# A change to a kernel

A Trainium2 kernel in Tile. Each change is traced through the code before it is run; then its result is given, and at the end why.

## The kernel

This version passes the check below. Parts that the changes do not touch are left out, as marked.

~~~python
# ... lines 1 to 3 stand in the diff
import concourse.tile as tile
from concourse import mybir
from concourse._compat import with_exitstack
F32 = mybir.dt.float32
I32 = mybir.dt.int32
AF = mybir.ActivationFunctionType
ALU = mybir.AluOpType
P = 128
C = 192
H = 56
W = 56
T = H * W
CH = 224
NCH = T // CH
WCOLS = 448
SHIFT = 2 * W
NEG_INF = -1e38
EPS = 1e-5
NLAYERS = 3
TABLES = "natural_log_exp_and_others"
L = 448
NL = T // L
FCOLS = 640
GCOLS = 576
# ... lines 28 to 37 left out
def general_path(ctx: ExitStack, tc: tile.TileContext, x, wproj, wconv, wconst, ones, vecs, out):
    nc = tc.nc
    V, S, G, PE = nc.vector, nc.scalar, nc.gpsimd, nc.tensor
    npairs = x.shape[0] // 2
    const = ctx.enter_context(tc.tile_pool(name="const", bufs=1))
    big = ctx.enter_context(tc.tile_pool(name="big", bufs=3))
    work = ctx.enter_context(tc.tile_pool(name="work", bufs=20))
    half = ctx.enter_context(tc.tile_pool(name="half", bufs=4))
    small = ctx.enter_context(tc.tile_pool(name="small", bufs=2))
    psum = ctx.enter_context(tc.tile_pool(name="psum", bufs=3, space=bass.MemoryType.PSUM))
    psvar = ctx.enter_context(tc.tile_pool(name="psvar", bufs=1, space=bass.MemoryType.PSUM))
    AC = slice(0, 3, 2)
    ngen = [0]
    def name(s):
        ngen[0] += 1
        return f"{s}_{ngen[0]}"
# ... lines 54 to 56 left out
        return psum.tile([P, 3, 256], F32, tag="ps", name=name(s))
# ... lines 58 to 67 left out
        xt = big.tile([P, 3, T], F32, tag="big", name=name("x"))
# ... lines 69 to 76 left out
    gmat = const.tile([P, WCOLS], F32, tag="gmat", name="gmat")
    cmat = const.tile([P, WCOLS], F32, tag="cmat", name="cmat")
# ... lines 79 to 96 left out
    def project(ps, terms, n):
        last = len(terms) - 1
        for j in (0, 2):
            rows = slice(0, 64) if j == 0 else slice(64, P)
            for i, (w, r) in enumerate(terms):
                PE.matmul(ps[:, j, :n], w[:, 0:P], r(slice(0, P), j), start=(i == 0), stop=False)
                PE.matmul(ps[:, j, :n], w[rows, C : C + P], r(rows, 1), start=False, stop=(i == last))
            if j == 0:
                for i, (w, r) in enumerate(terms):
                    PE.matmul(ps[:, 1, :n], w[:, C + P : WCOLS], r(slice(0, P), 1), start=(i == 0), stop=False)
                    PE.matmul(ps[0:64, 1, :n], w[:, P:C], r(slice(0, P), 0), start=False, stop=(i == last))
                    PE.matmul(ps[64:P, 1, :n], w[:, P:C], r(slice(0, P), 2), start=False, stop=(i == last))
    def of(t):
        return lambda rows, j: t[rows, j, :]
# ... lines 111 to 119 left out
        wo = wsb[l][3]
        bt = small.tile([P, 3, 1], F32, tag="s3", name=name("lnb"))
# ... lines 122 to 124 left out
        ps = pstile("pswob")
        project(ps, [(wo, of(bt))], 1)
        wob = const.tile([P, 2], F32, tag=f"wob{l}", name=f"wob{l}")
# ... lines 128 to 143 left out
    params = [layer_params(l) for l in range(NLAYERS)]
    conv_inv, conv_bias = conv_params()
    def new_stats():
        return small.tile([P, 3, NCH, 6], F32, tag="stats", name=name("stats"))
# ... lines 148 to 150 left out
    def group_norm(stats):
        mv = small.tile([P, 3, 2], F32, tag="mv", name=name("mv"))
        for j in range(3):
            V.bn_aggr(mv[:, j, :], stats[:, j, :, :].rearrange("p c s -> p (c s)"))
        ps = pstile("psgm")
        project(ps, [(gmat, lambda rows, j: mv[rows, j, 0:1])], 1)
        nm = small.tile([P, 3, 1], F32, tag="nm", name=name("nm"))
        V.tensor_scalar(nm, ps[:, :, 0:1], -1.0, None, ALU.mult)
        t = small.tile([P, 3, 1], F32, tag="gt", name=name("gt"))
        V.tensor_add(t, mv[:, :, 0:1], nm)
        V.tensor_mul(t, t, t)
        V.tensor_add(t, t, mv[:, :, 1:2])
        ps = pstile("psgv")
        project(ps, [(gmat, of(t))], 1)
        rstd = small.tile([P, 3, 1], F32, tag="rstd", name=name("rstd"))
        tc.keep_in_program_order(S.activation(rstd, ps[:, :, 0:1], AF.Sqrt, bias=eps))
        V.reciprocal(rstd, rstd)
        return nm, rstd
# ... lines 169 to 174 left out
        todo = []
# ... lines 176 to 179 left out
        for step in range(len(todo) + max(lag for _, lag in stages)):
# ... lines 181 to 184 left out
        w, nw, u, _ = prm
# ... lines 186 to 191 left out
        def scan(s, key, init, data0, data1, op0, op1):
            t = wtile(key, CH + 1)
            if s.prev is None:
                G.memset(t[:, :, first : first + 1], init)
                start = t[:, :, first : first + 1]
            else:
                start = getattr(s.prev, key)[:, :, last : last + 1]
                G.tensor_copy(t[:, :, first : first + 1], start)
            for j in range(3):
                V.tensor_tensor_scan(
                    t[:, j, after][:, order], data0(j), data1[:, j, :][:, order], start[:, j, :], op0, op1
                )
            setattr(s, key, t)
# ... lines 205 to 222 left out
            v_ps = pstile("vps")
# ... lines 224 to 227 left out
            s.den = wtile("den")
# ... lines 229 to 247 left out
        _, _, _, wob = prm = params[l]
        wk, wv, wr, wo = wsb[l]
        nm, rstd = group_norm(stats)
# ... lines 251 to 253 left out
        new = new_stats()
# ... lines 255 to 257 left out
            kps = pstile("kps")
            project(kps, [(wk, of(s.xn))], CH)
            S.activation(k[:, :, s.cols], kps[:, :, :CH], AF.Copy)
        weights, sums, inverse, minus_y = wkv_stages(prm, k, wv, True)
# ... lines 262 to 270 left out
            rps = pstile("rps")
            project(rps, [(wr, of(s.xn))], CH)
            s.sg = wtile("sg")
# ... lines 274 to 281 left out
        weights, sums, inverse, minus_y = wkv_stages(prm, k, wv, False)
# ... lines 283 to 292 left out
            sq = wtile("sq")
            G.tensor_mul(sq, s.hc, s.hc)
            vp = psvar.tile([P, 2, 512], F32, tag="var", name=name("var"))
# ... lines 296 to 309 left out
            ops = pstile("ops")
# ... lines 311 to 326 left out
    def graph_conv(pr, xt, xn, nm, rstd):
        for c in range(NCH):
            normalize(xn[:, :, c * CH : (c + 1) * CH], xt, c, nm, rstd)
        for c in range(NCH):
            lo = c * CH
            cols = slice(lo, lo + CH)
            m, ml = wtile("m"), wtile("ml")
# ... lines 334 to 345 left out
            ps = pstile("cv")
            project(ps, [(wcx, lambda rows, j: xn[rows, j, cols]), (wcj, of(m))], CH)
            g = wtile("g")
            def gelu(js, i):
                S.activation(
                    g[:, js, :], ps[:, js, :CH], AF.Gelu,
                    bias=conv_bias[:, i : i + 1], scale=conv_inv[:, i : i + 1],
# ... lines 353 to 358 left out
    for pr in range(npairs):
        xt = x_cur
        stats = new_stats()
        for c in range(NCH):
            chunk_stats(stats, xt, c)
        for l in range(NLAYERS):
            stats = wkv_layer(l, xt, stats)
        nm, rstd = group_norm(stats)
        xn = big.tile([P, 3, T], F32, tag="big", name=name("xn"))
        if pr + 1 < npairs:
            x_cur = load_x(pr + 1)
        graph_conv(pr, xt, xn, nm, rstd)
@with_exitstack
def fast_path(ctx: ExitStack, tc: tile.TileContext, flag, x, wproj, wfold, wcfold, wconst, wgroup, sums, picks, vecs, out):
    nc = tc.nc
    V, S, G, PE = nc.vector, nc.scalar, nc.gpsimd, nc.tensor
    npairs = x.shape[0] // 2
    const = ctx.enter_context(tc.tile_pool(name="fconst", bufs=1))
# ... lines 377 to 387 stand in the diff
        ngen[0] += 1
        return f"{s}_{ngen[0]}"
# ... lines 390 to 400 stand in the diff
        return small.tile([P, 3, n], F32, tag=s, name=name(s))
    def by_channel(fn):
        fn(AC, 0)
        fn(slice(1, 2), 1)
# ... lines 405 to 411 stand in the diff
            nc.sync.dma_start(s.t[:, 0, :], x[b0, 0:P, cols])
            nc.sync.dma_start(s.t[LO, 1, :], x[b0, P:C, cols])
            nc.sync.dma_start(s.t[HI, 1, :], x[b1, P:C, cols])
            nc.sync.dma_start(s.t[:, 2, :], x[b1, 0:P, cols])
        else:
            nc.sync.dma_start(s.t, run.src[c])
        return s
    vec = const.tile([P, NVEC, 2], F32, tag="vec", name="fvec")
    nc.scalar.dma_start(vec, vecs)
    gmat = const.tile([P, GCOLS], F32, tag="gmat", name="fgmat")
    nc.scalar.dma_start(gmat, wgroup)
    ones = const.tile([P, 3, 32], F32, tag="sums", name="fsums")
    nc.scalar.dma_start(ones, sums)
    pick = const.tile([P, 3, P], F32, tag="picks", name="fpicks")
# ... lines 426 to 435 left out
    def packed(w):
        return lambda j, k: {
            (0, 0): w[:, 0:P], (2, 0): w[:, 0:P],
            (0, 1): w[LO, C : C + P], (2, 1): w[HI, C : C + P],
            (1, 1): w[:, C + P : WCOLS], (1, 0): w[:, P:C], (1, 2): w[:, P:C],
        }[j, k]
    def folded(w):
        return lambda j, k: {
            (0, 0): w[:, 0:P], (2, 0): w[:, C : C + P],
            (0, 1): w[LO, 2 * C : 2 * C + P], (2, 1): w[HI, 2 * C : 2 * C + P],
            (1, 1): w[:, 2 * C + P : FCOLS], (1, 0): w[:, P:C], (1, 2): w[:, C + P : 2 * C],
        }[j, k]
    def full_rows(w):
        return lambda j, k: {
            (0, 0): w[:, 0:P], (2, 0): w[:, 0:P],
# ... lines 451 to 475 stand in the diff
        return lambda rows, j: t[rows, j, :]
    NCHK = 3 * NL + 12
    ok = const.tile([P, NCHK], F32, tag="ok", name="fok")
    G.memset(ok, 1.0)
    limit = const.tile([P, NCHK], F32, tag="limit", name="flimit")
    G.memset(limit[:, 0 : 3 * NL + 3], SUM_MAX)
    G.memset(limit[:, 3 * NL + 3 : 3 * NL + 9], -EDGE_MIN)
    G.memset(limit[:, 3 * NL + 9 : NCHK], 0.0)
    def require(cols, value, bound, op):
        t = small.tile([P, cols.stop - cols.start], F32, tag=f"t{cols.stop - cols.start}", name=name("req"))
# ... lines 486 to 492 left out
    def layer_params(l):
# ... lines 494 to 500 left out
        S.activation(dec, w, AF.Exp, scale=-1.0)
        for j in range(3):
            S.activation(edge[:, j, :], w[:, column(j)], AF.Exp, scale=-float(T))
            S.activation(grow[:, j, :], w[:, column(j)], AF.Exp, scale=float(T))
        G.tensor_scalar(edge, edge, -1.0, None, ALU.mult)
        uw = small.tile([P, 2], F32, tag="p2", name=name("uw"))
        V.tensor_sub(uw, vec[:, b + U_, :], w)
        require(slice(0, 2), uw, UW_MIN, ALU.is_ge)
        require(slice(0, 2), uw, UW_MAX, ALU.is_le)
        S.activation(cc, uw, AF.Exp)
        V.tensor_scalar(cc, cc, -1.0, None, ALU.add)
        wo = wos[l]
        bt = stile("lnb")
# ... lines 514 to 520 stand in the diff
        V.tensor_scalar(wo[:, 0:C], wo[:, 0:C], vec[:, b + GAMMA_, 0:1], None, ALU.mult)
        V.tensor_scalar(wo[:, C:WCOLS], wo[:, C:WCOLS], vec[:, b + GAMMA_, 1:2], None, ALU.mult)
        rest = small.tile([P, C], F32, tag="rest", name=name("rest"))
        V.tensor_copy(rest[:, 0:P], wo[:, C : C + P])
# ... lines 525 to 531 stand in the diff
        V.tensor_copy(wo[HI, C + P + 64 : WCOLS], ps[1][HI, P:C])
        return dec, cc, edge, grow, wob, packed(wo)
    def conv_params():
        inv = const.tile([P, 2], F32, tag="inv", name="finv")
        cb = const.tile([P, 2], F32, tag="cb", name="fcb")
        tmp = const.tile([P, 2], F32, tag="cbt", name="fcbt")
        S.activation(inv, vec[:, BNV, :], AF.Sqrt, bias=eps)
# ... lines 539 to 544 left out
    conv_inv, conv_bias = conv_params()
    cslot = Slot("cmat")
    cmat = cslot.t[:, 0, :]
    nc.scalar.dma_start(cmat, wconst[1])
# ... lines 549 to 596 stand in the diff
            run.weights = kv, None
        else:
            nc.sync.dma_start(kv, wfold[run.l, :, 0:2, :])
# ... lines 600 to 634 stand in the diff
            )
        return s
    def save(run, key, s, col):
        run.carry[key] = stile("c" + key)
        if key == "q":
            S.activation(run.carry[key], s.t[:, :, col : col + 1], AF.Copy)
        else:
            G.tensor_copy(run.carry[key], s.t[:, :, col : col + 1])
    def bonus(run, dst, e, state):
# ... lines 644 to 688 stand in the diff
        den.give()
        if c in (0, NL - 1):
            edge, grow = params[run.l][2:4]
            chk = run.chk[:, 3 * NL : 3 * NL + 9].rearrange("p (k j o) -> p k j o", k=3, o=1)
            col = 0 if c == 0 else L - 1
# ... lines 694 to 762 stand in the diff
        chunk_stats(run.new, xs.t, c, h.t)
# ... lines 764 to 818 stand in the diff
        nc.sync.dma_start(out[b0, 0:P, cols], g.t[:, 0, :])
        nc.sync.dma_start(out[b0, P:C, cols], g.t[LO, 1, :])
        nc.sync.dma_start(out[b1, P:C, cols], g.t[HI, 1, :])
        nc.sync.dma_start(out[b1, 0:P, cols], g.t[:, 2, :])
# ... lines 823 to 932 stand in the diff
    PE.matmul(ps[0:32, 0:1], ones[:, 0, :], least, start=True, stop=True)
    V.tensor_scalar(flag, ps[0:1, 0:1], (P - 0.5) / C, None, ALU.is_lt)
def kernel_body(tc: tile.TileContext, x, wproj, wconv, wconst, ones, vecs, wfold, wcfold, wgroup, sums, picks, out):
    with tc.tile_pool(name="flag", bufs=1) as pool:
# ... lines 937 to 939 left out
        with tc.If(again > 0):
            general_path(tc, x, wproj, wconv, wconst, ones, vecs, out)
# ... lines 942 to 960 left out
def _lay_out(inputs):
# ... lines 962 to 978 left out
    ones = np.full((P, P), 1.0 / C, np.float32)
# ... lines 980 to 985 left out
def kernel(**inputs):
# ... lines 987 to 991 left out
    for key, a in _lay_out(inputs).items():
        a = np.ascontiguousarray(a)
        arrays[f"in_{key}_dram"] = a
        args.append(nc.dram_tensor(f"in_{key}_dram", a.shape, mybir.dt.from_np(a.dtype), kind="ExternalInput").ap())
    args.append(nc.dram_tensor("out_0_dram", (shape[0], C, T), F32, kind="ExternalOutput").ap())
# ... lines 997 to 1000 left out
~~~

## The check

Each version is built for the chip and then run in the instruction-level simulator with its race detector on. The run must end, and the outputs must be finite and agree with the reference within bounds. A version can fail by a data race, a semaphore race, a deadlock, NaN or inf, wrong values, a read of memory that it has not written, or a refusal by the build. The simulator fills memory that was never written with NaN and refuses most reads of bytes that still belong to an earlier tile. Tile gives a tile its slot at its first write; tiles of one tag take their slots in the order in which the code first writes them, while other ready work may be reordered; a deadlock over slots is found when the kernel is built. The race detector takes semaphore waits and drains, with what follows from them, as order. Queue order serves between TensorE's matmuls and transposes, except in the row-tile case below; on another engine it does not order a compute instruction's write after an earlier compute instruction's read, whatever the distance. It also counts as data races, when nothing orders them, two engines on one PSUM bank and 32-partition quadrant, reads included; two matmuls from different row tiles of one tiling mode into one bank and quadrant; and two Pool instructions in which different Q7 cores both read or both write the same 16 partitions, the cores being counted from each operand's start partition. A wait on an engine's compute instruction covers its earlier compute instructions. Most reads of SBUF or PSUM bytes last written under another tensor's name are refused, padding included.

## Change 1, to the kernel above

~~~diff
--- before.py
+++ after.py
@@ -1,3 +1,4 @@
+STEP=[0];LIVE=[];PEAK=[0]
 from contextlib import ExitStack
 import numpy as np
 import concourse.bass as bass
@@ -377,11 +378,12 @@
     wpool = ctx.enter_context(tc.tile_pool(name="fweights", bufs=2))
     keep = ctx.enter_context(tc.tile_pool(name="fkeep", bufs=1))
     row = ctx.enter_context(tc.tile_pool(name="frow", bufs=2))
-    small = ctx.enter_context(tc.tile_pool(name="fsmall", bufs=3))
+    small = ctx.enter_context(tc.tile_pool(name="fsmall", bufs=4))
     dram = ctx.enter_context(tc.tile_pool(name="fdram", bufs=1, space=bass.MemoryType.DRAM))
     psum = ctx.enter_context(tc.tile_pool(name="fpsum", bufs=7, space=bass.MemoryType.PSUM))
     psconst = ctx.enter_context(tc.tile_pool(name="fpsconst", bufs=1, space=bass.MemoryType.PSUM))
     AC = slice(0, 3, 2)
+    ORDER = (0, 2, 1)
     LO, HI = slice(0, 64), slice(64, P)
     ngen = [0]
     def name(s):
@@ -390,11 +392,13 @@
     free = [f"slot{i}" for i in range(NSLOTS)]
     class Slot:
         def __init__(self, what):
+            LIVE.append(what); PEAK[0]=max(PEAK[0],len(LIVE)); self.what=what
+            if not free: print('LIVE',sorted(LIVE), STEP); raise SystemExit
             self.tag = free.pop(0)
             self.full = keep.tile([P, 3, L + 2], F32, tag=self.tag, name=name(what))
             self.t = self.full[:, :, 0:L]
         def give(self):
-            free.append(self.tag)
+            free.append(self.tag); LIVE.remove(self.what)
     def bank(s):
         return psum.tile([P, 512], F32, tag="ps", name=name(s))
     def stile(s, n=1):
@@ -405,7 +409,7 @@
     def column(j):
         return slice(j % 2, j % 2 + 1)
     def load_chunk(run, c):
-        s = Slot("x")
+        s = Slot(f"x{run.pr}.{run.l}.{c}")
         if run.l == 0:
             b0, b1 = 2 * run.pr, 2 * run.pr + 1
             cols = slice(c * L, (c + 1) * L)
@@ -451,25 +455,21 @@
             (0, 1): w[:, C : C + P], (2, 1): w[:, C + P : C + 2 * P],
             (1, 1): w[:, C + 2 * P : GCOLS], (1, 0): w[:, P:C], (1, 2): w[:, P:C],
         }[j, k]
-    def project(ps, terms, n):
-        last = len(terms) - 1
-        for i, (w, r) in enumerate(terms):
-            PE.matmul(ps[0][:, :n], w(0, 0), r(slice(0, P), 0), start=(i == 0), stop=False)
-            PE.matmul(ps[2][:, :n], w(2, 0), r(slice(0, P), 2), start=(i == 0), stop=False)
-            PE.matmul(ps[0][:, :n], w(0, 1), r(LO, 1), start=False, stop=(i == last))
-            PE.matmul(ps[2][:, :n], w(2, 1), r(HI, 1), start=False, stop=(i == last))
-        project_rest(ps[1], terms, n)
-    def project_rest(ps, terms, n):
-        last = len(terms) - 1
-        for i, (w, r) in enumerate(terms):
-            PE.matmul(ps[:, :n], w(1, 1), r(slice(0, P), 1), start=(i == 0), stop=False)
-            PE.matmul(ps[LO, :n], w(1, 0), r(slice(0, P), 0), start=False, stop=(i == last))
-            PE.matmul(ps[HI, :n], w(1, 2), r(slice(0, P), 2), start=False, stop=(i == last))
+    def project(ps, w, r, n, start=True, stop=True):
+        PE.matmul(ps[0][:, :n], w(0, 0), r(slice(0, P), 0), start=start, stop=False)
+        PE.matmul(ps[2][:, :n], w(2, 0), r(slice(0, P), 2), start=start, stop=False)
+        PE.matmul(ps[0][:, :n], w(0, 1), r(LO, 1), start=False, stop=stop)
+        PE.matmul(ps[2][:, :n], w(2, 1), r(HI, 1), start=False, stop=stop)
+        project_rest(ps[1], w, r, n, start, stop)
+    def project_rest(ps, w, r, n, start=True, stop=True):
+        PE.matmul(ps[:, :n], w(1, 1), r(slice(0, P), 1), start=start, stop=False)
+        PE.matmul(ps[LO, :n], w(1, 0), r(slice(0, P), 0), start=False, stop=stop)
+        PE.matmul(ps[HI, :n], w(1, 2), r(slice(0, P), 2), start=False, stop=stop)
     def project_small(ps, w, r, n):
         for j in (0, 2):
             PE.matmul(ps[:, j * n : j * n + n], w(j, 0), r(slice(0, P), j), start=True, stop=False)
             PE.matmul(ps[:, j * n : j * n + n], w(j, 1), r(slice(0, P), 1), start=False, stop=True)
-        project_rest(ps[:, n : 2 * n], [(w, r)], n)
+        project_rest(ps[:, n : 2 * n], w, r, n)
     def banks(s):
         return [bank(s) for _ in range(3)]
     def of(t):
@@ -514,7 +514,7 @@
         for j in range(3):
             V.tensor_copy(bt[:, j, :], vec[:, b + BETA_, column(j)])
         ps = banks("pswob")
-        project(ps, [(packed(wo), of(bt))], 1)
+        project(ps, packed(wo), of(bt), 1)
         wob = const.tile([P, 2], F32, tag=f"wob{l}", name=f"fwob{l}")
         V.tensor_copy(wob[:, 0:1], ps[0][:, 0:1])
         V.tensor_copy(wob[:, 1:2], ps[1][:, 0:1])
@@ -525,7 +525,7 @@
         V.tensor_copy(rest[LO, P:C], wo[LO, C + P : C + P + 64])
         V.tensor_copy(rest[HI, P:C], wo[HI, C + P + 64 : WCOLS])
         ps = banks("psctr")
-        project(ps, [(packed(cmat), lambda rows, j: rest[rows, :] if j == 1 else wo[rows, 0:C])], C)
+        project(ps, packed(cmat), lambda rows, j: rest[rows, :] if j == 1 else wo[rows, 0:C], C)
         V.tensor_copy(wo[:, 0:C], ps[0][:, 0:C])
         V.tensor_copy(wo[:, C : C + P], ps[1][:, 0:P])
         V.tensor_copy(wo[LO, C + P : C + P + 64], ps[1][LO, P:C])
@@ -549,48 +549,63 @@
     params = [layer_params(l) for l in range(NLAYERS)]
     cslot.give()
     class Run:
-        def __init__(self, pr, l, stats, src, first):
+        def __init__(self, pr, l, stats, src=None, first=None):
             self.pr, self.l, self.stats, self.src = pr, l, stats, src
-            self.xa, self.xb = {}, {}
+            self.xa, self.xb, self.xz = {}, {}, {}
             if first is not None:
                 self.xa[0] = first
             self.begun = False
+            self.bias, self.carry, self.ps = {}, {}, {}
+            self.ek, self.ekv, self.h, self.den, self.sg, self.rs = {}, {}, {}, {}, {}, {}
+            self.m, self.ml = {}, {}
     def new_stats():
         return small.tile([P, 2, 3, NL], F32, tag="stats", name=name("stats"))
     def chunk_stats(stats, xt, c, junk):
-        for j in range(3):
+        for j in ORDER:
             S.activation(junk[:, j, :], xt[:, j, :], AF.Identity, accum_out=stats[:, 0, j, c : c + 1])
             S.activation(junk[:, j, :], xt[:, j, :], AF.Square, accum_out=stats[:, 1, j, c : c + 1])
-    def group_norm(run):
+    def norm_sums(run):
         mv = small.tile([P, 2, 3], F32, tag="mv", name=name("mv"))
         V.tensor_reduce(mv, run.stats, mybir.AxisListType.X, ALU.add)
-        ps = bank("psg")
-        project_small(ps, full_rows(gmat), lambda rows, j: mv[rows, :, j], 2)
-        m = ps[:, 0:6].rearrange("p (j s) -> p j s", s=2)
-        nm = stile("nm")
+        run.ps["g"] = bank("psg")
+        project_small(run.ps["g"], full_rows(gmat), lambda rows, j: mv[rows, :, j], 2)
+    def norm_var(run):
+        m = run.ps["g"][:, 0:6].rearrange("p (j s) -> p j s", s=2)
+        nm = run.nm = stile("nm")
         V.tensor_scalar(nm, m[:, :, 0:1], -1.0 / T, None, ALU.mult)
-        t = stile("gt")
         m2 = stile("m2")
         V.tensor_mul(m2, nm, nm)
-        var = stile("var")
+        var = run.var = stile("var")
         V.scalar_tensor_tensor(var, m[:, :, 1:2], 1.0 / T, m2, ALU.mult, ALU.subtract)
         V.tensor_scalar(var, var, EPS, None, ALU.add)
-        rstd = stile("rstd")
+        rstd = run.rstd = stile("rstd")
         S.activation(rstd, var, AF.Ln)
         S.activation(rstd, rstd, AF.Exp, scale=-0.5)
         run.chk = small.tile([P, NCHK], F32, tag="chk", name=name("chk"))
         mean_check = run.chk[:, 3 * NL + 9 : NCHK].rearrange("p (j o) -> p j o", o=1)
         V.scalar_tensor_tensor(mean_check, var, -MEAN_MAX, m2, ALU.mult, ALU.add)
-        V.tensor_mul(t, rstd, rstd)
-        V.tensor_mul(t, t, var)
-        V.tensor_scalar(t, t, -0.5, 1.5, ALU.mult, ALU.add)
-        V.tensor_mul(rstd, rstd, t)
-        return nm, rstd
     def fold(eng, w, rstd):
         eng.tensor_scalar(w[:, :, 0:C], w[:, :, 0:C], rstd[:, 0, :], None, ALU.mult)
         eng.tensor_scalar(w[:, :, C : 2 * C], w[:, :, C : 2 * C], rstd[:, 2, :], None, ALU.mult)
         eng.tensor_scalar(w[:, :, 2 * C : FCOLS], w[:, :, 2 * C : FCOLS], rstd[:, 1, :], None, ALU.mult)
-    def load_weights(run):
+    def norm_fold(run):
+        rstd, t = run.rstd, stile("gt")
+        V.tensor_mul(t, rstd, rstd)
+        V.tensor_mul(t, t, run.var)
+        V.tensor_scalar(t, t, -0.5, 1.5, ALU.mult, ALU.add)
+        V.tensor_mul(rstd, rstd, t)
+        w, wr = run.weights
+        if run.l == NLAYERS:
+            V.tensor_sub(w[:, 0, :], w[:, 0, :], w[:, 1, :])
+        fold(V, w, rstd)
+        run.w = [folded(w[:, 0, :]), folded(w[:, 1, :])]
+        if run.l < NLAYERS:
+            fold(G, wr, rstd)
+            run.w.append(folded(wr[:, 0, :]))
+            run.new = new_stats()
+        run.begun = True
+    norms = []
+    def begin_later(run):
         kv = wpool.tile([P, 2, FCOLS], F32, tag="kv", name=name("wkv"))
         if run.l == NLAYERS:
             nc.sync.dma_start(kv, wcfold)
@@ -600,35 +615,42 @@
             r = wpool.tile([P, 1, FCOLS], F32, tag="r", name=name("wr"))
             nc.sync.dma_start(r, wfold[run.l, :, 2:3, :])
             run.weights = kv, r
-    def begin(run):
-        run.begun = True
-        run.nm, rstd = group_norm(run)
-        w, wr = run.weights
-        if run.l == NLAYERS:
-            V.tensor_sub(w[:, 0, :], w[:, 0, :], w[:, 1, :])
-        fold(V, w, rstd)
-        run.w = [folded(w[:, 0, :]), folded(w[:, 1, :])]
-        if run.l == NLAYERS:
-            run.bias = stile("cvb")
+        norms.extend((part, run) for part in (norm_sums, norm_var, norm_fold))
+    def gap():
+        if norms:
+            part, run = norms.pop(0)
+            part(run)
+    def begin_now(run):
+        while not run.begun:
+            gap()
+    def load_ahead(unit):
+        if unit is None:
             return
-        fold(G, wr, rstd)
-        run.w.append(folded(wr[:, 0, :]))
-        run.bias, run.carry = {}, {}
-        run.new = new_stats()
-        run.ek, run.ekv, run.h, run.den, run.sg, run.rs = {}, {}, {}, {}, {}, {}
-    def product(run, what, w, xs, first, sign=1.0):
-        ps = banks(what)
+        kind, run, c = unit
+        chunks = {"A": run.xa, "C": run.xa, "B": run.xb, "Z": run.xz}[kind]
+        if c not in chunks and (kind, c) != ("B", NL - 1):
+            chunks[c] = load_chunk(run, c)
+        if kind == "C" and c not in run.xb:
+            ring = run.xb[c] = Slot("ring")
+            nc.sync.dma_start(ring.t[:, :, 0:SHIFT], run.src[(c - 1) % NL][:, :, L - SHIFT : L])
+            nc.sync.dma_start(ring.t[:, :, SHIFT : 2 * SHIFT], run.src[(c + 1) % NL][:, :, 0:SHIFT])
+    def product(run, what, w, xs, first, eng, sign=1.0):
+        ps = run.ps[what] = banks(what)
         n = L + 1 if first else L
-        project(ps, [(w, lambda rows, j: xs.full[rows, j, 0:n])], n)
+        if first:
+            G.tensor_copy(xs.full[:, :, L : L + 1], run.nm)
+        project(ps, w, lambda rows, j: xs.full[rows, j, 0:n], n)
         if first:
             b = run.bias[what] = stile(what)
-            for j in range(3):
-                V.tensor_scalar(b[:, j, :], ps[j][:, L : L + 1], sign, None, ALU.mult)
-        return ps, run.bias[what]
+            for j in ORDER:
+                if eng is S:
+                    S.activation(b[:, j, :], ps[j][:, L : L + 1], AF.Identity, scale=sign)
+                else:
+                    V.tensor_copy(b[:, j, :], ps[j][:, L : L + 1])
     def scan(run, key, data, order, first, last):
         dec = params[run.l][0]
         s = Slot(key)
-        for j in range(3):
+        for j in ORDER:
             init = 0.0 if first else run.carry[key][:, j, :]
             V.tensor_tensor_scan(
                 s.t[:, j, order], dec[:, column(j)].to_broadcast([P, L]), data.t[:, j, order], init, ALU.mult, ALU.add
@@ -644,45 +666,40 @@
         cc = params[run.l][1]
         by_channel(lambda js, i: V.scalar_tensor_tensor(
             dst.t[:, js, :], e.t[:, js, :], cc[:, i : i + 1], state.t[:, js, :], ALU.mult, ALU.add))
-    def invert(s):
-        S.activation(s.t, s.t, AF.Ln)
-        S.activation(s.t, s.t, AF.Exp, scale=-1.0)
     AHEAD, BACK = slice(0, L, 1), slice(None, None, -1)
-    def a_load(run, c):
-        if c not in run.xa:
-            run.xa[c] = load_chunk(run, c)
     def a_keys(run, c):
-        xs = run.xa[c]
-        if c == 0:
-            G.tensor_copy(xs.full[:, :, L : L + 1], run.nm)
-        ps, b = product(run, "kps", run.w[0], xs, c == 0)
-        e = run.ek[c] = Slot("ek")
-        for j in range(3):
-            S.activation(e.t[:, j, :], ps[j][:, 0:L], AF.Exp, bias=b[:, j, :])
-    def a_q(run, c):
-        q = scan(run, "q", run.ek[c], AHEAD, c == 0, c == NL - 1)
-        save(run, "q", q, L - 1)
-        den = run.den[c] = Slot("den")
-        bonus(run, den, run.ek[c], q)
-        q.give()
-        invert(den)
+        product(run, "k", run.w[0], run.xa[c], c == 0, S)
+        ps, e = run.ps["k"], Slot("ek")
+        run.ek[c] = e
+        for j in ORDER:
+            S.activation(e.t[:, j, :], ps[j][:, 0:L], AF.Exp, bias=run.bias["k"][:, j, :])
     def a_values(run, c):
         xs = run.xa.pop(c)
-        ps, b = product(run, "vps", run.w[1], xs, c == 0)
+        product(run, "v", run.w[1], xs, c == 0, V)
         if c == NL - 1:
             run.xb[c] = xs
         else:
             xs.give()
-        e = run.ekv[c] = Slot("ekv")
-        for j in range(3):
+    def a_ekv(run, c):
+        e, ps, b = Slot("ekv"), run.ps["v"], run.bias["v"]
+        run.ekv[c] = e
+        for j in ORDER:
             V.scalar_tensor_tensor(e.t[:, j, :], ps[j][:, 0:L], b[:, j, :], run.ek[c].t[:, j, :], ALU.add, ALU.mult)
+    def a_q(run, c):
+        run.den[c] = scan(run, "q", run.ek[c], AHEAD, c == 0, c == NL - 1)
+        save(run, "q", run.den[c], L - 1)
     def a_p(run, c):
-        p = scan(run, "p", run.ekv[c], AHEAD, c == 0, c == NL - 1)
+        run.h[c] = scan(run, "p", run.ekv[c], AHEAD, c == 0, c == NL - 1)
         if c < NL - 1:
-            save(run, "p", p, L - 1)
-        run.h[c] = Slot("h")
-        bonus(run, run.h[c], run.ekv[c], p)
-        p.give()
+            save(run, "p", run.h[c], L - 1)
+    def a_den(run, c):
+        bonus(run, run.den[c], run.ek[c], run.den[c])
+    def a_num(run, c):
+        bonus(run, run.h[c], run.ekv[c], run.h[c])
+    def ln(s):
+        S.activation(s.t, s.t, AF.Ln)
+    def exp_minus(s):
+        S.activation(s.t, s.t, AF.Exp, scale=-1.0)
     def a_y(run, c):
         den = run.den.pop(c)
         G.tensor_mul(run.h[c].t, run.h[c].t, den.t)
@@ -694,69 +711,80 @@
             G.tensor_mul(chk[:, 1 if c == 0 else 2], run.ek[c].t[:, :, col : col + 1], edge)
             if c == NL - 1:
                 G.tensor_mul(chk[:, 0], run.carry["q"], grow)
-    def b_load(run, c):
-        if c not in run.xb:
-            run.xb[c] = load_chunk(run, c)
-    def b_q(run, c):
-        q = scan(run, "q", run.ek[c], BACK, c == NL - 1, c == 0)
-        if c > 0:
-            save(run, "q", q, 0)
-        bonus(run, run.ek[c], run.ek[c], q)
-        q.give()
-        invert(run.ek[c])
     def b_gate(run, c):
-        xs = run.xb[c]
-        if c == NL - 1:
-            G.tensor_copy(xs.full[:, :, L : L + 1], run.nm)
-        ps, b = product(run, "rps", run.w[2], xs, c == NL - 1, -1.0)
+        product(run, "r", run.w[2], run.xb[c], c == NL - 1, S, -1.0)
+        ps, b = run.ps["r"], run.bias["r"]
         sg = run.sg[c] = Slot("sg")
-        for j in range(3):
+        for j in ORDER:
             at = j * NL + c
             S.activation(
                 sg.t[:, j, :], ps[j][:, 0:L], AF.Exp, bias=b[:, j, :], scale=-1.0, accum_out=run.chk[:, at : at + 1]
             )
+    def b_sigmoid(run, c):
+        sg = run.sg[c]
         S.activation(sg.t, sg.t, AF.Ln, bias=1.0)
-        S.activation(sg.t, sg.t, AF.Exp, scale=-1.0)
+        exp_minus(sg)
+    def b_q(run, c):
+        run.q = scan(run, "q", run.ek[c], BACK, c == NL - 1, c == 0)
+        if c > 0:
+            save(run, "q", run.q, 0)
+    def b_den(run, c):
+        bonus(run, run.ek[c], run.ek[c], run.q)
+        run.q.give()
+        ln(run.ek[c])
+        exp_minus(run.ek[c])
     def b_p(run, c):
-        p = scan(run, "p", run.ekv[c], BACK, c == NL - 1, c == 0)
+        run.p = scan(run, "p", run.ekv[c], BACK, c == NL - 1, c == 0)
         if c > 0:
-            save(run, "p", p, 0)
-        bonus(run, run.ekv[c], run.ekv[c], p)
-        p.give()
+            save(run, "p", run.p, 0)
+    def b_num(run, c):
+        bonus(run, run.ekv[c], run.ekv[c], run.p)
+        run.p.give()
     def b_mix(run, c):
-        y, h, sg = run.ekv.pop(c), run.h[c], run.sg.pop(c)
-        G.tensor_mul(y.t, y.t, run.ek[c].t)
-        G.tensor_add(h.t, h.t, y.t)
-        G.tensor_mul(h.t, h.t, sg.t)
+        y, h, sg, den = run.ekv.pop(c), run.h[c], run.sg.pop(c), run.ek[c]
+        for j in ORDER:
+            G.tensor_mul(y.t[:, j, :], y.t[:, j, :], den.t[:, j, :])
+            G.tensor_add(h.t[:, j, :], h.t[:, j, :], y.t[:, j, :])
+            G.tensor_mul(h.t[:, j, :], h.t[:, j, :], sg.t[:, j, :])
         y.give()
         sg.give()
-    def b_norm(run, c):
+    def b_squares(run, c):
+        h, sq = run.h[c].t, run.ek[c].t
+        for j in ORDER:
+            S.activation(sq[:, j, :], h[:, j, :], AF.Square)
+    def b_sums(run, c):
         h, sq = run.h[c].t, run.ek.pop(c)
-        S.activation(sq.t, h, AF.Square)
-        st = bank("st")
-        parts = ((h, 0, 1), (h, 2, 2), (sq.t, 0, 1), (sq.t, 2, 2))
-        for i, (t, a, _) in enumerate(parts):
-            PE.matmul(st[32 * i : 32 * i + 32, :L], ones[:, 0, :], t[:, a, :], start=True, stop=False)
-        for i, (t, _, b) in enumerate(parts):
-            PE.matmul(st[32 * i : 32 * i + 32, :L], ones[:, b, :], t[:, 1, :], start=False, stop=True)
+        st = run.ps["st"] = bank("st")
+        for a, t in ((0, h), (2, sq.t)):
+            for i in (0, 1):
+                PE.matmul(st[32 * (a + i) : 32 * (a + i) + 32, :L], ones[:, 0, :], t[:, 2 * i, :], start=True, stop=False)
+            for i in (0, 1):
+                PE.matmul(st[32 * (a + i) : 32 * (a + i) + 32, :L], ones[:, 1 + i, :], t[:, 1, :], start=False, stop=True)
         sq.give()
-        rs = run.rs[c] = row.tile([P, L], F32, tag="rs", name=name("rs"))
+    def b_rs1(run, c):
+        rs, st = row.tile([P, L], F32, tag="rs", name=name("rs")), run.ps["st"]
+        run.rs[c] = rs
         S.activation(rs[HI, :], st[LO, :L], AF.Square)
+    def b_rs2(run, c):
+        rs, st = run.rs[c], run.ps["st"]
         V.tensor_sub(rs[HI, :], st[HI, :L], rs[HI, :])
         S.activation(rs[HI, :], rs[HI, :], AF.Ln, bias=eps4[HI, :])
         S.activation(rs[HI, :], rs[HI, :], AF.Exp, scale=-0.5)
+    def b_spread(run, c):
+        rs = run.rs.pop(c)
+        ps = run.ps["rsb"] = banks("rsb")
+        for j, rows in ((0, slice(64, 96)), (2, slice(96, P)), (1, HI)):
+            PE.matmul(ps[j][:, :L], pick[rows, j, :], rs[rows, :], start=True, stop=True)
     def b_scale(run, c):
-        h, rs = run.h[c].t, run.rs.pop(c)
-        for j in range(3):
-            ps = bank("rsb")
-            PE.matmul(ps[:, :L], pick[HI, j, :], rs[HI, :], start=True, stop=True)
-            V.tensor_mul(h[:, j, :], h[:, j, :], ps[:, :L])
+        h, ps = run.h[c].t, run.ps["rsb"]
+        for j in ORDER:
+            V.tensor_mul(h[:, j, :], h[:, j, :], ps[j][:, :L])
     def b_out(run, c):
-        wob, wo = params[run.l][4:6]
-        h, xs = run.h.pop(c), run.xb.pop(c)
-        ps = banks("ops")
-        project(ps, [(wo, of(h.t))], L)
-        for j in range(3):
+        run.ps["o"] = banks("ops")
+        project(run.ps["o"], params[run.l][5], of(run.h[c].t), L)
+    def b_x(run, c):
+        wob, ps, h, xs = params[run.l][4], run.ps["o"], run.h.pop(c), run.xb.pop(c)
+        for j in ORDER:
             xj = xs.t[:, j, :]
             V.scalar_tensor_tensor(xj, ps[j][:, 0:L], wob[:, column(j)], xj, ALU.add, ALU.add)
         nc.sync.dma_start(run.dst[c], xs.t)
@@ -764,55 +792,59 @@
         h.give()
         if c == 0:
             require_all(run.chk, slice(0, NCHK))
-            run.first = xs
+            nxt = run.follow
+            nxt.stats, nxt.src = run.new, run.dst
+            nxt.xa[0] = xs
+            begin_later(nxt)
         else:
             xs.give()
-    def c_load(run, c):
-        if c not in run.xa:
-            run.xa[c] = load_chunk(run, c)
-        ring = run.xb[c] = Slot("ring")
-        nc.sync.dma_start(ring.t[:, :, 0:SHIFT], run.src[(c - 1) % NL][:, :, L - SHIFT : L])
-        nc.sync.dma_start(ring.t[:, :, SHIFT : 2 * SHIFT], run.src[(c + 1) % NL][:, :, 0:SHIFT])
-    def c_max(run, c):
+    def c_rows(run, c):
         xs, ring = run.xa[c], run.xb.pop(c)
+        m, xt = Slot("m"), xs.t
+        run.m[c] = m
+        E = L - SHIFT
         if c == 0:
             G.tensor_copy(xs.full[:, :, L : L + 1], run.nm)
-        xt = xs.t
-        m, ml = Slot("m"), Slot("ml")
-        run.m, run.ml = m, ml
-        E = L - SHIFT
+            G.tensor_copy(m.full[:, :, L : L + 1], run.nm)
         V.tensor_max(m.t[:, :, 0:SHIFT], ring.t[:, :, 0:SHIFT], xt[:, :, SHIFT : 2 * SHIFT])
         V.tensor_max(m.t[:, :, SHIFT:E], xt[:, :, 0 : E - SHIFT], xt[:, :, 2 * SHIFT : L])
         V.tensor_max(m.t[:, :, E:L], xt[:, :, E - SHIFT : E], ring.t[:, :, SHIFT : 2 * SHIFT])
         ring.give()
-        for j in range(3):
+    def c_columns(run, c):
+        m, xt, ml = run.m[c].t, run.xa[c].t, Slot("ml")
+        run.ml[c] = ml
+        for j in ORDER:
             xr = xt[:, j, :].rearrange("p (r w) -> p r w", w=W)
             mr = ml.t[:, j, :].rearrange("p (r w) -> p r w", w=W)
             V.tensor_max(mr[:, :, 2 : W - 2], xr[:, :, 0 : W - 4], xr[:, :, 4:W])
             V.tensor_max(mr[:, :, 0:2], xr[:, :, W - 2 : W], xr[:, :, 2:4])
             V.tensor_max(mr[:, :, W - 2 : W], xr[:, :, W - 4 : W - 2], xr[:, :, 0:2])
-        V.tensor_max(m.t, m.t, ml.t)
-        V.tensor_max(m.t, m.t, xt)
+        V.tensor_max(ml.t, ml.t, xt)
+        V.tensor_max(m, m, ml.t)
+    def c_product(run, c, half):
+        n = L + 1 if c == 0 else L
+        if half == 0:
+            run.ps["c"] = banks("cv")
+        s = (run.xa if half == 0 else run.m)[c]
+        project(run.ps["c"], run.w[half], lambda rows, j: s.full[rows, j, 0:n], n, half == 0, half == 1)
+        if half == 1:
+            run.m.pop(c).give()
+    def c_end(run, c, more):
+        xs, g, ps = run.xa.pop(c), run.ml.pop(c), run.ps["c"]
         if c == 0:
-            G.tensor_copy(m.full[:, :, L : L + 1], run.nm)
-    def c_out(run, c):
-        xs, m, g = run.xa.pop(c), run.m, run.ml
-        n = L + 1 if c == 0 else L
-        ps = banks("cv")
-        project(ps, [(w, lambda rows, j, t=t: t.full[rows, j, 0:n]) for w, t in ((run.w[0], xs), (run.w[1], m))], n)
-        m.give()
-        if c == 0:
-            for j in range(3):
+            run.bias["c"] = stile("cvb")
+            for j in ORDER:
                 V.tensor_scalar(
-                    run.bias[:, j, :], ps[j][:, L : L + 1], conv_inv[:, column(j)], conv_bias[:, column(j)],
+                    run.bias["c"][:, j, :], ps[j][:, L : L + 1], conv_inv[:, column(j)], conv_bias[:, column(j)],
                     ALU.mult, ALU.add,
                 )
-        for j in range(3):
-            tc.keep_in_program_order(S.activation(
-                g.t[:, j, :], ps[j][:, 0:L], AF.Gelu, bias=run.bias[:, j, :], scale=conv_inv[:, column(j)]
-            ))
-        tc.keep_in_program_order(S.preload_act_table_set(TABLES))
-        V.tensor_add(g.t, g.t, xs.t)
+        for j in ORDER:
+            S.activation(
+                g.t[:, j, :], ps[j][:, 0:L], AF.Gelu, bias=run.bias["c"][:, j, :], scale=conv_inv[:, column(j)]
+            )
+        if not more:
+            S.preload_act_table_set(TABLES)
+        G.tensor_add(g.t, g.t, xs.t)
         xs.give()
         b0, b1 = 2 * run.pr, 2 * run.pr + 1
         cols = slice(c * L, (c + 1) * L)
@@ -823,110 +855,259 @@
         g.give()
         if c == NL - 1:
             require_all(run.chk, slice(3 * NL + 9, NCHK))
-    def z_load(run, c):
-        run.xz[c] = load_chunk(run, c)
     def z_stats(run, c):
         xs = run.xz.pop(c)
         chunk_stats(run.stats, xs.t, c, xs.t)
         xs.give()
-    def ahead_of(run):
-        nxt = Run(run.pr, run.l + 1, run.new, run.dst, run.first)
+    chains = []
+    for pr in range(npairs):
+        runs = [Run(pr, 0, new_stats() if pr < 2 else None)]
+        for l in range(NLAYERS):
+            runs[-1].follow = Run(pr, l + 1, None)
+            runs[-1].dst = [dram.tile([P, 3, L], F32, tag=f"x{pr}_{l}_{c}", name=name("xd")) for c in range(NL)]
+            runs.append(runs[-1].follow)
+        chains.append(runs)
+    def front(run):
+        return [("C" if run.l == NLAYERS else "A", run, c) for c in range(NL)]
+    streams = [[r for runs in chains[s::2] for r in runs] for s in range(min(2, npairs))]
+    steps = [[None, u, None] for u in front(streams[0][0])]
+    todo = [streams[0][1:], list(streams[1]) if len(streams) > 1 else []]
+    ready = [streams[0][0], None]
+    turn = 0
+    while ready[turn] is not None:
+        run, other = ready[turn], 1 - turn
         units = []
-        if nxt.l < NLAYERS:
-            units = [[("A", nxt, c)] for c in range(NL)]
-            return units, nxt
-        units = [[("C", nxt, c)] for c in range(NL)]
-        pr = run.pr + 2
-        if pr >= npairs:
-            return units, None
-        more, fresh = start_of(pr)
+        ready[other] = None
+        while todo[other]:
+            r = todo[other].pop(0)
+            units += front(r)
+            if r.l < NLAYERS:
+                ready[other] = r
+                break
+        steps.append([("B", run, NL - 1), None, None])
+        for c in reversed(range(NL - 1)):
+            steps.append([("B", run, c), units.pop(0) if units else None, None])
+        steps += [[None, u, None] for u in units]
+        if len(streams) == 1 or ready[other] is None:
+            units = []
+            while todo[turn]:
+                r = todo[turn].pop(0)
+                units += front(r)
+                if r.l < NLAYERS:
+                    ready[turn] = r
+                    break
+            else:
+                ready[turn] = None
+            steps += [[None, None, None]] + [[None, u, None] for u in units]
+        else:
+            turn = other
+    at = {(u[1].pr, u[1].l, u[2]): i for i, (_, u, _) in enumerate(steps) if u is not None}
+    for pr in range(1, npairs):
         for c in range(NL):
-            units[c] += more[c]
-        return units + more[NL:], fresh
-    def start_of(pr):
-        run = Run(pr, 0, new_stats(), None, None)
-        run.xz = {}
-        return [[("Z", run, c)] for c in range(NL)] + [[("A", run, c)] for c in range(NL)], run
-    LOADS = {"A": a_load, "C": c_load, "Z": z_load}
-    pending, loaded, weighted = [], set(), set()
-    def prefetch(back, units):
-        for kind, run, c in units:
-            if (kind, run, c) not in loaded:
-                loaded.add((kind, run, c))
-                LOADS[kind](run, c)
-            if kind in "AC" and run not in weighted:
-                weighted.add(run)
-                load_weights(run)
-        if back is not None:
-            b_load(*back)
-    def step(back, units, back_next, units_next):
-        prefetch(back, units)
-        late = list(pending)
-        pending.clear()
-        for kind, run, c in units:
-            if kind in "AC" and not run.begun:
-                begin(run)
-        ua = [(run, c) for kind, run, c in units if kind == "A"]
-        uc = [(run, c) for kind, run, c in units if kind == "C"]
-        uz = [(run, c) for kind, run, c in units if kind == "Z"]
-        for u in ua:
-            a_keys(*u)
-        if back:
-            b_q(*back)
-        for u in late:
-            b_norm(*u)
-        prefetch(back_next, units_next)
-        for u in ua:
-            a_q(*u)
-        for u in uc:
-            c_max(*u)
-        if back:
-            b_gate(*back)
-        for u in late:
-            b_scale(*u)
-        if back:
-            b_p(*back)
-            b_mix(*back)
-            pending.append(back)
-        for u in late:
-            b_out(*u)
-        for u in ua:
-            a_values(*u)
-            a_p(*u)
-            a_y(*u)
-        for u in uc:
-            c_out(*u)
-        for u in uz:
-            z_stats(*u)
-    def play(steps):
-        for i, (back, units) in enumerate(steps):
-            nxt = steps[i + 1] if i + 1 < len(steps) else (None, [])
-            step(back, units, *nxt)
-    streams = [start_of(s) for s in range(min(2, npairs))]
-    tc.keep_in_program_order(S.preload_act_table_set(TABLES))
-    units, run = streams[0]
-    play([(None, u) for u in units])
-    current, nextup = run, (streams[1] if len(streams) > 1 else ([], None))
-    while current is not None:
-        run, (units, other) = current, nextup
-        run.dst = [dram.tile([P, 3, L], F32, tag=f"x{run.pr}_{run.l}_{c}", name=name("xd")) for c in range(NL)]
-        steps = [((run, NL - 1), [])]
-        units = list(units)
-        for c in reversed(range(NL - 1)):
-            steps.append(((run, c), units.pop(0) if units else []))
-        steps += [(None, u) for u in units]
-        play(steps)
-        if pending and (other is None):
-            step(None, [], None, [])
-        if other is not None and pending:
-            raise AssertionError("a backward half that has not ended")
-        follow, fresh = ahead_of(run)
-        if other is None:
-            play([(None, u) for u in follow])
-            current, nextup = fresh, ([], None)
+            steps[at[pr - 1, 0, c]][2] = ("Z", chains[pr][0], c)
+    starts = {}
+    for pr in range(npairs):
+        starts.setdefault(max(0, at[pr, 0, 0] - 2), []).append(chains[pr][0])
+    def end_of_norm(l, *between):
+        b_rs1(*l)
+        for fn in between:
+            fn()
+        b_rs2(*l)
+    def keys_ahead(nfront):
+        if nfront is not None:
+            begin_now(nfront[1])
+            if nfront[0] == "A":
+                a_keys(*nfront[1:])
+    def both(b, f, late, tardy, nback, nfront):
+        kind, a = f[0], f[1:]
+        load_ahead(nback)
+        b_q(*b)
+        b_den(*b)
+        if late and not tardy:
+            b_spread(*late)
+            b_scale(*late)
+            b_out(*late)
+        b_sigmoid(*b)
+        b_p(*b)
+        if kind == "C":
+            c_rows(*a)
+            c_columns(*a)
+        b_num(*b)
+        b_mix(*b)
+        if kind == "A":
+            a_values(*a)
+        if late and not tardy:
+            b_x(*late)
+        load_ahead(nfront)
+        if kind == "A":
+            a_ekv(*a)
+        if late and tardy:
+            b_squares(*late)
+            b_sums(*late)
+            end_of_norm(late)
+        if nback is not None:
+            b_gate(*nback[1:])
+        if kind == "A":
+            a_q(*a)
+            gap()
+            if late and tardy:
+                b_spread(*late)
+                b_scale(*late)
+                b_out(*late)
+            a_p(*a)
+            gap()
+            b_squares(*b)
+            b_sums(*b)
+            a_den(*a)
+            den = a[0].den[a[1]]
+            if late and tardy:
+                b_x(*late)
+            ln(den)
+            end_of_norm(b, lambda: exp_minus(den))
+            a_num(*a)
+            a_y(*a)
+            gap()
         else:
-            current, nextup = other, (follow, fresh)
-    play([(None, u) for u in nextup[0]])
+            if late and tardy:
+                b_spread(*late)
+                b_scale(*late)
+                b_out(*late)
+            c_product(*a, 0)
+            b_squares(*b)
+            b_sums(*b)
+            c_product(*a, 1)
+            if late and tardy:
+                b_x(*late)
+            end_of_norm(b)
+            c_end(*a, False)
+            gap()
+            gap()
+            gap()
+        keys_ahead(nfront)
+        return False
+    def forward_alone(f, late, tardy, nback, nfront):
+        kind, a = f[0], f[1:]
+        load_ahead(nback)
+        if kind == "C":
+            c_rows(*a)
+        else:
+            a_values(*a)
+            if nfront is not None and nfront[1].begun and nfront[0] == "A":
+                load_ahead(nfront)
+                keys_ahead(nfront)
+                nfront = None
+        if late and tardy:
+            b_squares(*late)
+            b_sums(*late)
+            end_of_norm(late)
+        if kind == "A":
+            a_q(*a)
+            a_den(*a)
+            gap()
+            ln(a[0].den[a[1]])
+            exp_minus(a[0].den[a[1]])
+            a_ekv(*a)
+            gap()
+        else:
+            c_columns(*a)
+            c_product(*a, 0)
+        if late:
+            b_spread(*late)
+            b_scale(*late)
+        if nback is not None:
+            b_gate(*nback[1:])
+        if late:
+            b_out(*late)
+        if kind == "A":
+            a_p(*a)
+            gap()
+            a_num(*a)
+            a_y(*a)
+        else:
+            c_product(*a, 1)
+            c_end(*a, nfront is not None and nfront[0] == "C" and not late)
+            gap()
+            gap()
+            gap()
+        load_ahead(nfront)
+        if late:
+            b_x(*late)
+        keys_ahead(nfront)
+    def backward_alone(b, late, tardy, nback, nfront):
+        load_ahead(nback)
+        load_ahead(nfront)
+        if late and tardy:
+            b_squares(*late)
+            b_sums(*late)
+            end_of_norm(late)
+        b_q(*b)
+        gap()
+        b_den(*b)
+        gap()
+        b_sigmoid(*b)
+        b_p(*b)
+        gap()
+        b_num(*b)
+        b_mix(*b)
+        if late:
+            b_spread(*late)
+            b_scale(*late)
+            b_out(*late)
+            b_x(*late)
+        if nback is not None:
+            b_gate(*nback[1:])
+        keys_ahead(nfront)
+    def neither(late, tardy, nback, nfront):
+        if late and tardy:
+            b_squares(*late)
+            b_sums(*late)
+            end_of_norm(late)
+        if late:
+            b_spread(*late)
+            b_scale(*late)
+            b_out(*late)
+            b_x(*late)
+        load_ahead(nback)
+        load_ahead(nfront)
+        if nback is not None:
+            b_gate(*nback[1:])
+        keys_ahead(nfront)
+    with tc.manual_schedule(engines={PE.engine, V.engine, S.engine, G.engine, nc.sync.engine}):
+        S.preload_act_table_set(TABLES)
+        first = chains[0][0]
+        for c in range(NL):
+            load_ahead(("Z", first, c))
+        for c in range(NL):
+            z_stats(first, c)
+        load_ahead(steps[0][1])
+        late, tardy = None, False
+        for i, (b, f, z) in enumerate(steps):
+            STEP[0]=(i,b and (b[0],b[1].pr,b[1].l,b[2]),f and (f[0],f[1].pr,f[1].l,f[2]),z and z[2])
+            nback, nfront, _ = steps[i + 1] if i + 1 < len(steps) else (None, None, None)
+            for run in starts.get(i, ()):
+                begin_later(run)
+            if i == 0:
+                begin_now(first)
+                keys_ahead(f)
+            if z is not None:
+                if z[1].stats is None:
+                    z[1].stats = new_stats()
+                load_ahead(z)
+            if b and f:
+                both(b[1:], f, late, tardy, nback, nfront)
+                late, tardy = b[1:], False
+            elif f:
+                forward_alone(f, late, tardy, nback, nfront)
+                late = None
+            elif not b:
+                neither(late, tardy, nback, nfront)
+                late = None
+            else:
+                backward_alone(b[1:], late, tardy, nback, nfront)
+                late, tardy = b[1:], True
+            if z is not None:
+                z_stats(*z[1:])
+        assert late is None
     least = small.tile([P, 1], F32, tag="least", name="fleast")
     V.tensor_reduce(least, ok, mybir.AxisListType.X, ALU.min)
     ps = bank("psok")
~~~

### Trace

1. Hunks in order.
 - `STEP`, `LIVE`, `PEAK`: host-side bookkeeping, with a `SystemExit` when `free` is empty.
 - `fsmall` goes from 3 to 4 buffers; `ORDER` is added; slot names in `load_chunk` change.
 - `project` and `project_rest` take one (w, r) pair and `start`/`stop`.
 - `Run` holds more dictionaries. `group_norm` and `begin` are split into `norm_sums`, `norm_var` and `norm_fold`, queued in `norms` and popped by `gap()`.
 - `product` keeps its banks in `run.ps`.
 - The A stages scan directly into `den` and `h`. The B stages are split, and `b_spread` uses 32-row matmuls. The C stages are split in two product halves.
 - The driver is new: `steps`, `at`, `starts`, `both`, `forward_alone`, `backward_alone`, `neither`, inside `tc.manual_schedule`.

2. Slots. Does the pool run dry? After a front half a run holds 7 `ek`, 7 `ekv` and 7 `h`, which is 21. The first `both` adds `x`, `sg`, `q`/`p`, the next front's `x` and `ek`, and the late chunk's `x`. The count comes to about 27 or 28. `NSLOTS` stands in a part left out, so the limit cannot be compared. The removed code also held 21 per run and took separate `q` and `p` slots on the front side, so growth is not evident. The question stays open for want of the constant.

3. PSUM tag "ps", 7 banks.
 - `both` with A and an early `late`: `o` (3) live from `b_out` to `b_x`, `v` (3) from `a_values` to `a_ekv`. That is 6, or 7 with a pending "psg".
 - `both` with C and `tardy`: `o` 3, `cv` 3 and `st` 1 make 7. A pending "psg" would make 8, but the `keys_ahead` of the preceding step runs `begin_now` for the C run, and C steps take all three gaps at the end.
 - `forward_alone` with C: `cv` 3 plus `rsb`, `r` or `o` 3 gives 6.
 No deadlock follows from these counts.

4. Accumulation of the C product. Half 0 passes `start=True, stop=False`, half 1 `start=False, stop=True`, on the same three banks. In between, `b_sums` writes only its own bank `st`. A `first_mm` clears bits of its own bank and written quadrants only, as the Trainium skill's PSUM page states, so the partial sums survive. `n` is 449 for c = 0, within 512. Correct.

5. `b_sums` and `b_spread`. The sums go to quadrants 0 and 1 (`h`, batches 0 and 1) and quadrants 2 and 3 (squares), each with its own start. `b_spread` reads `rs` rows 64:96 for j=0, 96:128 for j=2 and HI for j=1, into three different banks, so different row tiles never share a bank there. The skill's TensorE page allows row starts at 0/32/64/96. `rs[HI, :]` is written whole by `b_rs1` and `b_rs2`. That `pick` has zeros in the dropped rows rests on a part left out; the block layout of `st` makes it natural.

6. In-place bonuses. `bonus(run, run.den[c], run.ek[c], run.den[c])` reads and writes the same elements. `save(run, "q", run.den[c], L - 1)` is traced before it, so Tile orders the later write after that read. `b_squares` overwrites `ek` only after `b_mix` has consumed it as `den`. Holds.

7. Schedule by hand, T = 3136, L = 448, NL = 7. Indices 0..6 are `[None, A(pair 0, l 0, c), None]`. For two or more pairs, index 7 is `[B(0,0,6), None, None]` and index 8 is `[B(0,0,5), A(1,0,0), None]`. Hence `at[0,0,c] = c` and `at[1,0,0] = 8`.

8. Who writes pair 1's statistics? `steps[at[pr - 1, 0, c]][2] = ("Z", chains[pr][0], c)` puts chunk c's statistics on step c. The loop calls `z_stats(*z[1:])` at the end of the step, after `forward_alone`. So column 6 of pair 1's `stats` is written at the end of step 6.

9. Who reads them? `starts.setdefault(max(0, at[pr, 0, 0] - 2), [])` gives 8 - 2 = 6. At the start of step 6 `begin_later(run)` appends `norm_sums`, `norm_var`, `norm_fold` for pair 1. Is `norms` otherwise occupied, so that these parts wait? Pair 0's three were consumed at i = 0 by `begin_now(first)`, and no `b_x` has run yet. The list holds only pair 1's parts.

10. Step 6 runs `forward_alone` with kind A. After `a_den(*a)` comes `gap()`, which pops `norm_sums(pair 1)`: `V.tensor_reduce(mv, run.stats, ...)` over `[P, 2, 3, 7]`. Columns 0..5 were written in steps 0..5; column 6 has not been. Its writer, `accum_out=stats[:, 0, j, c : c + 1]` with c = 6, is issued only after `forward_alone` returns. Tile sees a read traced before the write, so it orders the write after the read and cannot mend this. The second gap then runs `norm_var`, and the third `norm_fold`, on that sum.

11. Could the bytes hold something valid? "stats" has four slots in `fsmall`. Pair 0's tile takes one at its first write and pair 1's another; the `new_stats()` of pair 0 is first written later, in `b_x`. Pair 1's slot is thus fresh under its tag, and column 6 is memory never written. The reduce reads the NaN fill.

12. Later effect. `nm`, `rstd` and the folded weights of pair 1 would turn NaN. The check columns might then send the run to `general_path`, which rewrites `out`, but that comes after the bad read.

13. Dependence on the batch. With a single pair there is no Z work in `steps` and the fault does not arise. The input shape is in a part left out; the two-stream code is plainly meant for two or more pairs.

14. Other pairs' starts. Pair 0's l = 1 run enters `norms` from `b_x` at c = 0, after every column of its `run.new` has been written by `chunk_stats`, so that path is in order. `begin_now` therefore never spins on an unqueued run there.

15. Weighing. The slot total is unknowable from the printed lines. The read of pair 1's `stats` column 6 one chunk too early is certain on every schedule, since Tile orders the write traced later after that read, given two pairs. The forecast is a read of never-written memory at pair 1's `norm_sums`, with NaN as its visible form.

Verdict before the run: it reads memory that it has not written, or goes out of bounds (chance of passing: 14 in 100).

### Result

The version read memory that it had not written, or went out of bounds.

~~~text
RuntimeError: Attempt to read data for sbuf tensor stats_60_320 (id: 53) accessed memory that's partially uninitialized
~~~

## Trying a fix

Steps 8 to 10 of the trace already found this: `stats_60_320` is most likely pair 1's `stats`, and the part never written is column 6 of 7. The slip is the `- 2` in `starts`, which queues `norm_sums` for step 6, ahead of that step's closing `z_stats`.

~~~diff
--- before.py
+++ after.py
@@ -908,5 +908,5 @@
     starts = {}
     for pr in range(npairs):
-        starts.setdefault(max(0, at[pr, 0, 0] - 2), []).append(chains[pr][0])
+        starts.setdefault(max(0, at[pr, 0, 0] - 1), []).append(chains[pr][0])
     def end_of_norm(l, *between):
         b_rs1(*l)
~~~

Pair 1 now enters `norms` at step 7, after `z_stats` of step 6. The three `gap()` calls of `backward_alone` run its three parts before `keys_ahead` needs the weights. The single "psg" bank is read before `b_gate` takes three more, and the data slots do not change. Later pairs start after their statistics too. The main risk is a second fault in the new driver, or a slot limit, since `NSLOTS` is not printed. Chance of passing: 66 in 100.

The patched version passed the check.

The run confirms that starting pair 1 at step 7 clears the refusal and that no second fault follows in the simulator; it was not run on a chip. The patch cures the fault. It gives up one step of lead for the weight loads and norms of later pairs too, whose start at `- 2` was already late enough. Calling `z_stats` before `forward_alone` is another place, untested.

## Why change 1 failed

The deciding rule comes from the check: bytes must be written before they are read. Tile orders a traced read before a later write, so it keeps the fault. Before the change, `start_of` put all `("Z", run, c)` units ahead of the run's `("A", run, c)` units, and `begin(run)` was called only at the first A unit. On a chip, column 6 would be whatever the bytes held, and it enters `nm` and `rstd`: harm by the code, though whether the kernel's own flag would then rerun `general_path` is not run.

The trace in hindsight. Steps 7 to 10 decided it, and their numbers recount. Step 11 holds on the slots: four `stats` slots, and `run.new` of pair 0 first written in `b_x`.

Step 15 and the last sentence of step 11 were wrong on one point: they had the reduce take in the NaN fill, with NaN as the visible form, but the simulator refused the read with an error, so the NaN values of step 12 were never reached.

Steps 2, 5 and 13 leaned on parts left out: `NSLOTS`, the contents of `pick`, the input shape. The runs settle part of that: the simulator was reached, so slots did not run out while the kernel was built, and a second pair was likely present. The patched version passes, which also bears out step 3's finding of no deadlock, though not each bank count, and the in-place bonuses of step 6 for the simulator.

To carry over. When work is split into queued parts popped at fixed points of a hand-built schedule, compute the step at which the last piece of each input is written and the first step at which the reader can be popped, counting where inside the step each one is issued.
